# A change to a kernel

A Trainium2 kernel in raw Bass. Each change is traced through the code before it is run; then its result is given, and at the end why.

## The inputs

From the reference program:

~~~python
kernel_name = 'mk_decoder_preln_d1_seqx_r8_495d3c'
~~~

The reference program's inputs, by name, type and shape:

~~~text
x: float32 [4, 256, 256]
ctx_512: float32 [4, 256, 64]
L0_attn_Wqkv: float32 [768, 256]
L0_attn_Wout: float32 [256, 256]
L0_xattn_Wq: float32 [64, 64]
L0_xattn_Wk: float32 [64, 64]
L0_xattn_gamma_raw: float32 []
L0_ffn_gate_w: float32 [256, 64]
L0_ffn_bias: float32 [64]
L0_ffn_w_gate: float32 [64, 256, 96]
L0_ffn_w_up: float32 [64, 256, 96]
L0_ffn_w_down: float32 [64, 96, 256]
L0_ffn_ws_gate: float32 [256, 96]
L0_ffn_ws_up: float32 [256, 96]
L0_ffn_ws_down: float32 [96, 256]
~~~

## The kernel

This version passes the check below. Parts that the changes do not touch are left out, as marked.

~~~python
from contextlib import ExitStack
import numpy as np
import concourse.bass as bass
from concourse import mybir
F32 = mybir.dt.float32
BF16 = mybir.dt.bfloat16
I32 = mybir.dt.int32
ALU = mybir.AluOpType
ACT = mybir.ActivationFunctionType
AX = mybir.AxisListType.X
P = 128
B, S, E = 4, 256, 256
T = B * S
NT = T // P
TPB = S // P
H, D = 16, 16
# ... lines 17 to 19 left out
NE, KE, FF = 64, 6, 96
NG, KG = 8, 4
# ... lines 22 to 28 left out
GROUPS = ((0, 2), (2, 4), (4, 6), (6, 8))
NG2 = len(GROUPS)
RA = 8
RP = 22
ROW = E + NE
QR = P // 4
LONG, REST = QR, CAP - QR
TPG = 3
NTL = NSM * TPG
TOP = 8 * T
# ... lines 39 to 47 stand in the diff
NQ = TPG
NS = NTL - NQ
WARM_IN, WARM = 10, 12
EPS = 1e-5
NEG = -1e30
TERMS_Q = (0, 0, 0, 1, 1, 2)
TERMS_K = (0, 1, 2, 0, 1, 0)
KT = len(TERMS_Q) * D
HPC = P // D
STEPS = [(step[:-1] if step[0] not in "FGK" else step[0], int(step[-1] if step[0] not in "FGK" else step[1:])) for step in """
    A1a0 X00 X10 A1b0 X20 A1a1 F12 A1c0 A2a0 X21 A1b1 A2b0 F4 A1c1 A2c0 F8 X30 A2d0 MT0 A1a2 A2a1 F4 A1d0 F12 X31 A1b2
    A2b1 A1a3 A1d1 F5 U00 U10 F4 A2c1 F2 U20 U30 A2d1 A1c2 A2a2 U40 R0 F4 A2b2 U50 F1 A2c2 A1d2 A1b3 MS0 F5 A2d2 F7 MT1
# ... lines 60 to 66 stand in the diff
T_UNITS = [("T", 1, 0), ("T", 0, 0), ("T", 0, 1), ("T", 1, 1), ("T", 0, 2), ("T", 0, 3)]
AREAS = {"gen": [], "proj": [], "unit": [], "out": []}
# ... lines 69 to 79 stand in the diff
        AREAS["out"] += [(0, _b - 1), (1, _b - 1)]
    if _st[0] == "U":
        _n = int(_st[1])
        AREAS["unit"] += [(T_UNITS[_n], _b - 1)] * (_b >= 1) + [(S_UNITS[_n], _b)] * (_b < B)
AREAS["unit"] += [("sg", 0), ("sg", 1)]
AREAS["gen"] += [("turned", NG2 - 1), ("slots", 0)]
LOGITS = [("out" if ("D3b", n) in BESIDE else "gen", ("lg", n)) for n in range(NG2)]
def nth(area, name):
    return AREAS[area].index(name)
def decoder_kernel(nc, x, cosT, sinT, ctxT, wxT, wqkvT, woT, gamma, gate_w, bias, w_gu, w_dn, ws_gu, ws_dn, out):
    token_dram = nc.dram_tensor("token_rows", [T + 1, ROW], F32, kind="Internal").ap()
    z_dram = nc.dram_tensor("expert_rows", [T * 8, E], F32, kind="Internal").ap()
    with ExitStack() as ctx:
# ... lines 93 to 96 left out
        def sem(name):
            return ctx.enter_context(nc.semaphore(name))
        res = sb("res", [P, NT, E])
        rows = sb("rows", [P, NT, ROW])
        x3 = rows[:, :, 0:E]
        share = rows[:, :, E:ROW]
        x3T = sb("x3T", [P, 2, T])
        adj = sb("adj", [P, NT, S])
        ring = sb("ring", [P, RA, 2, 2, 2, FF])
        ring_dn = sb("ring_dn", [P, RA, 2, E])
        identf = sb("identf", [P, P])
# ... lines 108 to 120 left out
        mv = sb("mv", [P, 3, TPB, 2])
        st6 = sb("st6", [P, TPB, 6])
        rstd = sb("rstd", [P, 3, TPB])
        srs = sb("srs", [P, TPB])
        gam = sb("gam", [P, 4])
        blank = sb("blank", [P, ROW])
        zero = blank[:, 0:E]
        cexp = sb("cexp", [P, 2])
        shift = sb("shift", [P, 3, TPB])
        grow = sb("grow", [P, TPB])
# ... lines 131 to 146 left out
        AT = "attention"
# ... lines 148 to 159 left out
        wo = cut(AT, 2, E)
        masks, masksT = cut(AT, P, dt=BF16), cut(AT, P, dt=BF16)
        sel = cut(AT, H, dt=BF16)
        late = ring[:, RA - 6:].rearrange("p r e c g f -> p (r e c g f)")[:, 0:H * S].bitcast(BF16).rearrange("p (a h s) -> p a h s", a=2, h=H)
# ... lines 164 to 173 left out
        onT = cut(AT, 2, S)
        rec = cut(AT, TPB, H)
        mix = otok
# ... lines 177 to 228 left out
        unit = pb("unit", [P, 2, 1024])
        proj = pb("proj", [P, 1024])
        gen = pb("gen", [P, 512])
# ... lines 232 to 238 left out
        table_out = sem("table_out")
        z_zeroed = sem("z_zeroed")
        ring_in = [sem(f"ring_in{i}") for i in range(RP)]
        gathered = [sem(f"gathered{i}") for i in range(NTL)]
        scattered = [sem(f"scattered{i}") for i in range(NY)]
        z_in = [sem(f"z_in{i}") for i in range(NZ)]
        out_done = [sem(f"out_done{i}") for i in range(NZ)]
        dve_step, act_step, pool_step = sem("dve_step"), sem("act_step"), sem("pool_step")
        full = {a: sem(f"{a}_full") for a in AREAS}
        free = {"gen": sem("gen_free"), "proj": sem("proj_free"), "out": sem("out_free"),
                "unit": [sem("unit_free0"), sem("unit_free1")]}
        ident_ready, pads_ready, const_ready, order_ready, pick_ready, moe_pads = (
            sem(n) for n in ("ident_ready", "pads_ready", "const_ready", "order_ready", "pick_ready", "moe_pads"))
# ... lines 252 to 257 stand in the diff
        x3_ready = sem("x3_ready")
        code_ready, share_ready, slots_ready = sem("code_ready"), sem("share_ready"), sem("slots_ready")
        sh_act = sem("sh_act")
        index_ready, weight_ready = sem("index_ready"), sem("weight_ready")
        xt_full, xt_free, gu_full, act_ready, hid_ready, ht_full, ht_free, y_full, y_free = (
            sem(n) for n in ("xt_full", "xt_free", "gu_full", "act_ready", "hid_ready", "ht_full", "ht_free",
                             "y_full", "y_free"))
        fin_ready, count_ready, hot_ready, last_full = (
            sem(n) for n in ("fin_ready", "count_ready", "hot_ready", "last_full"))
        def filled(eng, area, name):
            eng.wait_ge(full[area], nth(area, name) + 1)
        def emptied(eng, area, name):
            n = nth(area, name)
            if area == "unit":
                eng.wait_ge(free["unit"][n % 2], n // 2 + 1)
            else:
                eng.wait_ge(free[area], n + 1)
        def unit_free(name):
            return free["unit"][nth("unit", name) % 2]
        def unit_at(name):
            return unit[:, nth("unit", name) % 2, :]
        def gate_up_weights(p):
            s = p % RP
            if s < RA:
                return ring[:, s].rearrange("p e c g f -> p e c (g f)")
            return ring2[:, s - RA, 0:8 * FF].rearrange("p (e c n) -> p e c n", e=2, c=2)
# ... lines 284 to 295 stand in the diff
        block = ctx.enter_context(nc.Block())
        @block.sync
        def _(sp):
            xv = x.rearrange("(t p) e -> p t e", p=P)
            sp.dma_start(ctxs[0:DC, :], ctxT).then_inc(ctx_in, 16)
            sp.dma_start(wx[0:DC, :, 0:DC], wxT.rearrange("a k n -> k a n")).then_inc(ctx_in, 16)
            sp.dma_start(res[:, 0:TPB, :], xv[:, 0:TPB, :]).then_inc(x_in[0], 16)
            sp.dma_start(wqkv, wqkvT.rearrange("(c p) n -> p c n", p=P)).then_inc(wqkv_in, 16)
            sp.dma_start(cosb, cosT).then_inc(rope_in, 16)
            sp.dma_start(sinb, sinT).then_inc(rope_in, 16)
            sp.dma_start(gam[:, 0:1], gamma.to_broadcast((P, 1))).then_inc(gamma_in, 16)
            for b in range(1, B):
                sp.dma_start(res[:, TPB * b:TPB * b + TPB, :], xv[:, TPB * b:TPB * b + TPB, :]).then_inc(x_in[b], 16)
            sp.dma_start(wo, woT.rearrange("(c p) n -> p c n", p=P)).then_inc(wo_in, 16)
            sp.dma_start(gatew[:, :, :], gate_w.rearrange("(c p) n -> p c n", p=P)).then_inc(moe_in, 16)
            sp.dma_start(wsgu[:, :, :], ws_gu.rearrange("(c p) n -> p c n", p=P)).then_inc(moe_in, 16)
            sp.dma_start(wsdn[:, :], ws_dn).then_inc(moe_in, 16)
            sp.dma_start(biasb[:, :], bias.to_broadcast((P, NE))).then_inc(moe_in, 16)
            def ring_fill(p):
                sp.dma_start(gate_up_weights(p).rearrange("p e c n -> p (e c n)"), w_gu[p]).then_inc(ring_in[p % RP], 16)
                sp.dma_start(down_weights(p)[0:FF].rearrange("p e n -> p (e n)"), w_dn[p]).then_inc(ring_in[p % RP], 16)
            def stack(b, j):
                sp.wait_ge((part0, part1, part2)[j], b + 1)
                for a, dst, terms in ((0, qst, TERMS_Q), (1, kst, TERMS_K)):
                    src = parts[b % 2][:, j, 2 * a:2 * a + 2, :].rearrange("p c s -> p (c s)")
                    for n, term in enumerate(terms):
# ... lines 322 to 328 stand in the diff
                        filled(sp, "unit", (T_UNITS[-1], b - 3))
                    for j in range(3):
                        stack(b, j)
                    if b == B - 1:
                        sp.wait_ge(zero_ready, 1)
                        sp.dma_start(token_dram[T:T + 1], blank[0:1, :]).then_inc(table_out, 16)
# ... lines 335 to 348 stand in the diff
                ring_fill(p + RP)
            for s in range(NY):
                sp.wait_ge(scattered[s], 16 * len(range(s, NS, NY)))
            zv = z_dram.rearrange("(t p k) n -> t p k n", p=P, k=8)
            ov = out.rearrange("(t p) e -> t p e", p=P)
            def rows_in(i):
                t, cols = PIECES[i]
                sp.dma_start(zin[:, i % NZ, :, cols], zv[t, :, 0:KE, cols]).then_inc(z_in[i % NZ], 16)
            for i in range(NZ):
                rows_in(i)
            for i, (t, cols) in enumerate(PIECES):
                sp.wait_ge(fin_ready, i + 1)
# ... lines 361 to 366 left out
        def _(pe):
            mm = nc.tensor.matmul
            def claim(area, name):
                n = nth(area, name)
                if area == "unit":
                    if n >= 2:
                        pe.wait_ge(free["unit"][n % 2], n // 2)
                elif n >= 1:
                    pe.wait_ge(free[area], n)
            def context_projection(m):
                area, name, to = (("proj", ("QT", 0), proj), ("unit", ("KT", 0), unit_at(("KT", 0))))[m]
# ... lines 378 to 384 left out
            def similarity(u):
# ... lines 386 to 388 left out
                to = unit_at(("sim", u))
# ... lines 390 to 418 left out
            def s_unit(b, key):
# ... lines 420 to 422 left out
                for j in range(1024 // n):
                    h = 1024 // n * u + j
                    area = unit_at((key, b))[:, j * n:(j + 1) * n]
# ... lines 426 to 428 left out
            def t_unit(b, key):
# ... lines 430 to 432 left out
                for j in range(1024 // w):
                    h = 1024 // w * u + j
                    area = unit_at((key, b))[:, j * w:(j + 1) * w]
# ... lines 436 to 464 left out
            def units(n):
                def step(b):
# ... lines 467 to 470 left out
                    if b >= 1:
                        t_unit(b - 1, T_UNITS[n])
                    if b < B:
                        s_unit(b, S_UNITS[n])
                    if b >= 1 and n >= 3:
                        pv(b - 1, n - 3)
                return step
            def last_outputs(b):
# ... lines 479 to 490 stand in the diff
                for t in range(TPB):
                    for hg in range(4):
                        last = nc.tensor.transpose(proj[:, (4 * t + hg) * P:(4 * t + hg + 1) * P], oT[:, hg, t * P:(t + 1) * P], identf[:, :])
                last.then_inc(full["proj"], 1)
            def heads_by_dim(b):
                claim("gen", ("onT", b))
                emptied(pe, "proj", ("otok", b))
                for c in range(2):
                    for t in range(TPB):
# ... lines 500 to 515 stand in the diff
                last.then_inc(full["gen"], 1)
            def router(b):
                area, to = LOGITS[b][0], outp if ("D3b", b) in BESIDE else gen
                claim(*LOGITS[b])
                emptied(pe, "gen", ("x3T", b))
                pe.wait_ge(moe_in, 64)
                for t in range(TPB):
                    for c in range(2):
                        g = TPB * b + t
                        last = mm(to[:, t * NE:(t + 1) * NE], x3T[:, c, g * P:(g + 1) * P], gatew[:, c, :], start=(c == 0), stop=(c == 1))
                last.then_inc(full[area], 1)
# ... lines 527 to 533 left out
            def turn_codes(n):
                claim("gen", ("turned", n))
                pe.wait_ge(code_ready, n + 1)
                for t in range(*GROUPS[n]):
                    at, to = NE * (n < NG2 - 1 and t >= HALF), (t - GROUPS[n][0]) * P
                    last = mm(gen[at:at + NE, to:to + P], code[:, t, :], identf[:, :], start=True, stop=True, tile_position=(0, at))
                last.then_inc(full["gen"], 1)
            def slots_by_tile():
                claim("gen", ("slots", 0))
                pe.wait_ge(slots_ready, 2)
                for q in range(4):
                    to = gen[QR * q:QR * q + QR, 0:NTL].rearrange("p (g k) -> p g k", k=TPG)
# ... lines 546 to 631 left out
            for t in range(NT):
                to = tail_area[t][:, 0:E]
# ... lines 634 to 639 left out
        def _(sc):
            steps = [0]
            act_fn = nc.scalar.activation
# ... lines 643 to 649 left out
            def similarity(u):
                of = unit_at(("sim", u))
                for h in range(2):
                    if u == 0 and h == 0:
                        sc.wait_ge(sim_first, 1)
                    else:
                        filled(sc, "unit", ("sim", u))
                    t = 4 * u + TPB * h
                    nc.scalar.copy(simS[:, t:t + TPB, :].rearrange("p t s -> p (t s)"), of[:, TPB * S * h:TPB * S * (h + 1)]).then_inc(sim_ready, 1)
            def gates(u):
                if u == 0:
                    sc.wait_ge(gamma_in, 16)
                    act_fn(gam[:, 1:2], gam[:, 0:1], ACT.Sigmoid).then_inc(gamma_sig, 1)
                act_fn(adj[:, 4 * u:4 * u + 4, :].rearrange("p t s -> p (t s)"), unit_at(("sim", u)), ACT.Sigmoid,
# ... lines 664 to 670 stand in the diff
            def rows_of(b):
                return res[:, TPB * b:TPB * b + TPB, :]
            def norm1(b):
                if b >= 2:
                    filled(sc, "gen", ("xnT", b - 2))
                spread(xn[:, b % 2], rows_of(b), "ln1", b).then_inc(xn_ready, 1)
# ... lines 677 to 687 stand in the diff
                nc.scalar.copy(xnT[:, b % 2].rearrange("p c s -> p (c s)"), gen[:, :]).then_inc(free["gen"], 1)
            def values(b):
                filled(sc, "gen", ("v", b))
                if b == 0:
                    sc.wait_ge(vaug_ready, 1)
                if b >= 3:
                    filled(sc, "out", (1, b - 3))
                nc.scalar.copy(vaug[:, b % 3, :, :, 0:D], gen[:, :].rearrange("p (t h d) -> p t h d", t=TPB, h=H)).then_inc(free["gen"], 1)
            def first_part(b):
                sc.wait_ge(roped, b + 1)
                if b >= 2:
                    sc.wait_ge(stack_in[b - 2], 16 * 2 * len(TERMS_Q))
# ... lines 700 to 734 left out
            def scores(b):
                if b == 0:
                    filled(sc, "gen", ("v", B - 1))
                area, of = LOGITS[b][0], outp if ("D3b", b) in BESIDE else gen
                filled(sc, *LOGITS[b])
                act_fn(score[:, TPB * b:TPB * b + TPB, :], of[:, 0:TPB * NE].rearrange("p (t e) -> p t e", t=TPB), ACT.Sigmoid).then_inc(free[area], 1)
            def copy_codes(n):
                filled(sc, "gen", ("turned", n))
                t0, t1 = GROUPS[n]
                if n == NG2 - 1:
                    ins = act_fn(late_codes[0:NE, LISTED:], gen[0:NE, 0:TPB * P], ACT.Copy, scale=-1.0)
                for at, u0, u1 in ((0, t0, min(t1, HALF)), (NE, max(t0, HALF), t1)) if n < NG2 - 1 else ():
                    if u0 < u1:
                        ins = act_fn(early[at:at + NE, (u0 % HALF) * P:(u0 % HALF + u1 - u0) * P],
                                     gen[at:at + NE, (u0 - t0) * P:(u1 - t0) * P], ACT.Copy, scale=-1.0)
                ins.then_inc(free["gen"], 1)
            def shared_silu(n):
                filled(sc, "unit", ("sg", n))
                act_fn(ssh[0:FF, n * 512:(n + 1) * 512], unit_at(("sg", n))[0:FF, 0:512], ACT.Silu).then_inc(sh_act, 1)
            run = {"X0": lambda b: copy_queries(), "X2": similarity, "X3": gates,
                   "A1a": norm1, "D2": mixing, "N": moe_input, "A1b": norm_dims, "A1d": values, "A2b": first_part, "A2d": second_part, "ME": last_outputs,
                   "D1d": output_dims, "D3a": x3_dims, "D3b": scores, "P": copy_codes, **{f"U{n}": exponentials(n) for n in range(6)}}
            for stage, b in STEPS:
# ... lines 758 to 763 stand in the diff
            for m in range(NB + 3):
                if 0 <= m - 1 < NB:
                    n = m - 1
                    k = len(BUNDLES[n])
                    sc.wait_ge(gu_full, n + 1)
                    if n >= 2:
                        sc.wait_ge(hid_ready, n - 1)
                    gates = unit[:, 1, (n % 2) * 512:(n % 2) * 512 + k * E].rearrange("p (j w) -> p j w", j=k)
                    act_fn(act[:, n % 2, 0:k, :], gates[:, :, 0:FF], ACT.Silu).then_inc(act_ready, 1)
                if 0 <= m - 3 < NB:
                    n = m - 3
                    sc.wait_ge(y_full, n + 1)
# ... lines 776 to 784 left out
        def _(gp):
            steps = [0]
            def link(ins):
                steps[0] += 1
                ins.then_inc(pool_step, 1)
                gp.wait_ge(pool_step, steps[0])
            pool = nc.gpsimd
            link(pool.memset(cexp[:, 0:1], -0.5))
            link(pool.memset(identf[:, :], 0.0))
            pool.affine_select(out=identf[:, :], in_=identf[:, :], compare_op=ALU.not_equal, fill=1.0,
                               base=0, pattern=[[-1, P]], channel_multiplier=1).then_inc(ident_ready, 1)
            gp.wait_ge(ident_ready, 1)
# ... lines 797 to 802 stand in the diff
                pool.tensor_scalar(nmean[:, :], mv[:, k, :, 0], -1.0, None, ALU.mult)
                link(pool.tensor_scalar(srs[:, :], mv[:, k, :, 1], EPS, None, ALU.add))
                link(pool.tensor_tensor(rstd[:, k, :], srs[:, :], cexp[:, 0:1].broadcast_to((P, TPB)), ALU.pow))
                if kind == "ln2":
                    link(pool.tensor_scalar(rstd[:, k, :], rstd[:, k, :], gam[:, 2:3], None, ALU.mult))
                    link(pool.tensor_scalar(grow[:, :], rstd[:, k, :], 1.0, None, ALU.add))
                pool.tensor_tensor(shift[:, k, :], nmean[:, :], rstd[:, k, :], ALU.mult).then_inc(norm_ready, 1)
                gp.wait_ge(norm_ready, n + 1)
            def constants():
                link(pool.memset(vaug.rearrange("p a t h d -> p (a t h d)"), 0.0))
                pool.memset(vaug[:, :, :, :, D:D + 1].rearrange("p a t h o -> p (a t h) o"), 1.0).then_inc(vaug_ready, 1)
                gp.wait_ge(vaug_ready, 1)
# ... lines 815 to 823 left out
                for j in range(3):
                    end = pool.affine_select(out=sel, in_=sel, compare_op=ALU.not_equal, fill=1.0, base=-16 * j,
# ... lines 826 to 835 left out
            def moe_constants():
                link(pool.memset(owner[:, :, :], 1.0))
                for k, step, size, first in ((0, QR, QR, 0), (1, QR, QR, P), (2, REST, REST, 0)):
                    of = owner[:, k, :]
# ... lines 840 to 877 left out
                pool.memset(cand[:, :, NE:], 3 * NEG).then_inc(pick_ready, 1)
            last_token = gp.to_reg(T)
            last_row = gp.to_reg(T * 8 - 1)
            run = {"V": routing_constants, "A1a": lambda b: inverse_root("ln1", b), "A2a": times_sin, "A2b": rope_sum, "A2c": first_rest, "A2d": third_part,
                   "D1e": lambda b: inverse_root("ln2", b), "D2": lambda b: inverse_root("ln3", b)}
            for stage, b in STEPS:
                if (stage, b) == ("X0", 0):
# ... lines 885 to 894 stand in the diff
                                        in_offset=bass.IndirectOffsetOnAxis(ap=slot_from[:, i:i + 1], axis=0),
                                        bounds_check=last_token, oob_is_err=False).then_inc(gathered[i], 16)
            def scatter(i):
                gp.wait_ge(y_free, i + 1)
                pool.indirect_dma_start(out=z_dram, out_offset=bass.IndirectOffsetOnAxis(ap=slot_row[:, i:i + 1], axis=0),
                                        in_=y_at(i), in_offset=None, bounds_check=last_row,
                                        oob_is_err=False).then_inc(scattered[i % NY], 16)
            gp.wait_ge(index_ready, 1)
            gp.wait_ge(table_out, 16 * (B + 1))
            for i in range(LEAD):
                gather(i)
            gp.wait_ge(z_zeroed, 16 * NT)
# ... lines 907 to 911 left out
        def _(ve):
            steps = [0]
            v = nc.vector
            def mark(ins):
                steps[0] += 1
                ins.then_inc(dve_step, 1)
                return steps[0]
            def need(n):
                ve.wait_ge(dve_step, n)
            def link(ins):
                need(mark(ins))
            def adjacency():
                rounds = (TOPA - 1) // 8
                col = (TOPA - 1) % 8
                for t in range(0, NT, 2):
# ... lines 927 to 940 left out
                    for i in range(2):
                        need(last[i])
                        ins = v.scalar_tensor_tensor(adj[:, t + i, :], simS[:, t + i, :], best[:, i, col:col + 1], adj[:, t + i, :], ALU.is_ge, ALU.mult)
                        if i == 0:
                            end = mark(ins)
# ... lines 946 to 956 left out
            def stats(kind, b, src):
                k = int(kind[2]) - 1
                if NORMS.index((kind, b)):
                    ve.wait_ge(var_ready, NORMS.index((kind, b)))
                ends = [mark(v.bn_stats(st6[:, t, :], src[:, t, :])) for t in range(TPB)]
                if kind == "ln1" and b:
                    ve.wait_ge(xn_ready, b)
                if kind == "ln3" and b:
                    ve.wait_ge(x3_ready, b)
                for t in range(TPB):
                    need(ends[t])
                    ins = v.bn_aggr(mv[:, k, t, :], st6[:, t, :])
                ins.then_inc(var_ready, 1)
# ... lines 970 to 977 left out
            def rows_of(b):
                return res[:, TPB * b:TPB * b + TPB, :]
            def adj_of(b):
                return adj[:, TPB * b:TPB * b + TPB, :]
# ... lines 982 to 984 left out
            def rope_products(b):
# ... lines 986 to 990 left out
                ins = v.stream_shuffle(qks.rearrange("p m s -> p (m s)"), proj[:, :], [i ^ HPC for i in range(32)])
                if b == 0:
                    done = mark(ins)
                else:
                    ins.then_inc(shuffled, 1)
                v.tensor_tensor(qkc, pv, cosb.unsqueeze(1).broadcast_to((P, 4, S)), ALU.mult).then_inc(free["proj"], 1)
# ... lines 997 to 1018 left out
                    v.tensor_copy(nmT, genb[:, 0:S]).then_inc(free["gen"], 1)
            def maxima(i):
                def step(b):
                    if b == B:
                        return
                    key = S_UNITS[i]
                    _, t, u = key
                    n = P * (t + 1)
                    c = 1024 // n
                    filled(ve, "unit", (key, b))
                    v.tensor_reduce(nmax[:, t, c * u:c * u + c], unit_at((key, b)).rearrange("p (h k) -> p h k", k=n), axis=AX,
                                    op=ALU.max, negate=True).then_inc(unit_free((key, b)), 1)
                return step
            def shift_parts(b):
                if b == B:
                    return
                emptied(ve, "unit", (S_UNITS[-1], b))
                emptied(ve, "unit", (S_UNITS[-2], b))
                if b >= 1:
                    filled(ve, "gen", ("mT", b - 1))
                link(v.tensor_copy(nmp[:, :, 0:H], nmax))
                link(v.tensor_tensor(nmr, nmax, nmp[:, :, 0:H], ALU.subtract))
# ... lines 1041 to 1048 stand in the diff
                link(v.reciprocal(rec, ov[:, :, :, D]))
                if b >= 1:
# ... lines 1051 to 1069 stand in the diff
                ts = slice(t0, t1)
                gs = slice(t0 * NG, t1 * NG)
                if n == 0:
                    ve.wait_ge(stack_in[B - 1], 16 * 2 * len(TERMS_Q))
                    filled(ve, "gen", ("v", B - 1))
                    ve.wait_ge(pick_ready, 1)
                emptied(ve, *LOGITS[n])
                done = mark(v.tensor_tensor(sbias[:, ts], score[:, ts], biasb[:, :].unsqueeze(1).broadcast_to((P, nt, NE)), ALU.add))
# ... lines 1078 to 1100 left out
                done = mark(v.tensor_tensor(gsum[:, ts, 0:NG], tg(hi3), tg(lo3), ALU.add))
                yield
                need(done)
                for t in range(t0, t1):
                    done = mark(v.max(gtop[:, t, :], gsum[:, t, 0:NG]))
                    yield
                need(done)
                done = mark(v.tensor_copy(gpick[:, ts, 0:KG], gtop[:, ts, 0:KG]))
                yield
                need(done)
                for t in range(t0, t1):
                    done = mark(v.match_replace(gout[:, t, :], gpick[:, t, :], gsum[:, t, :], -NEG))
                    yield
                need(done)
                done = mark(v.tensor_scalar(gpen[:, ts], gout[:, ts, 0:NG], -NEG / 10, NEG, ALU.is_lt, ALU.mult))
                yield
                need(done)
                done = mark(v.tensor_tensor(cand[:, ts, 0:NE].rearrange("p t (g j) -> p t g j", g=NG),
# ... lines 1119 to 1122 left out
                for t in range(t0, t1):
                    done = mark(v.max(etop[:, t, :], cand[:, t, 0:NE]))
                    yield
                need(done)
                done = mark(v.tensor_copy(epick[:, ts, 0:KE], etop[:, ts, 0:KE]))
                yield
                need(done)
                for t in range(t0, t1):
                    done = mark(v.match_replace(eout[:, t, :], epick[:, t, :], cand[:, t, :], -NEG))
                    yield
                need(done)
                done = mark(v.tensor_scalar(chosen[:, ts], eout[:, ts, 0:NE], -NEG / 10, None, ALU.is_ge))
# ... lines 1135 to 1145 left out
                for t in range(t0, t1):
                    ins = v.scalar_tensor_tensor(code[:, t, :], rank[:, t, :], code0[:, t:t + 1], chosen[:, t, :], ALU.subtract, ALU.mult)
# ... lines 1148 to 1151 left out
                done = mark(v.reciprocal(wsum[:, ts], wsum[:, ts]))
# ... lines 1153 to 1185 left out
                v.tensor_scalar(slot_row[:, :], gen[:, 0:NTL], -1.0, float(TOP), ALU.mult, ALU.add).then_inc(free["gen"], 1)
# ... lines 1187 to 1192 left out
            def route_next(n):
# ... lines 1194 to 1197 left out
            def shared_hidden(n):
                ve.wait_ge(sh_act, n + 1)
                cols = slice(n * 512, (n + 1) * 512)
                v.tensor_tensor(hsh[0:FF, cols], ssh[0:FF, cols], unit_at(("sg", n))[0:FF, 512:1024], ALU.mult).then_inc(unit_free(("sg", n)), 1)
            def slot_weights(g):
                for i in range(TPG * g, TPG * g + TPG):
                    ve.wait_ge(gathered[i], 16)
                own = xg[:, TPG * g:TPG * g + TPG, E + EPG * g:E + EPG * g + EPG]
                need(mark(v.tensor_tensor(wpick, own, owner[:, :, :], ALU.mult)))
                v.reduce_sum(wslot[:, TPG * g:TPG * g + TPG], wpick, axis=AX).then_inc(weight_ready, 1)
                ve.wait_ge(weight_ready, g + 1)
            def one_hot(q):
                if q == 0:
                    ve.wait_ge(count_ready, 1)
                v.tensor_scalar(hot[:, q, :], count, slot_token[:, q:q + 1], None, ALU.is_equal).then_inc(hot_ready, 1)
# ... lines 1213 to 1219 stand in the diff
                if stage == "G":
                    route_some(b)
                if stage == "D1a":
                    while at_tile[0] < TPB * (b + 1):
                        fill(1)
                if stage in run:
                    run[stage](b)
# ... lines 1227 to 1232 left out
            for m in range(NB + 3):
                if m < NB:
# ... lines 1235 to 1241 left out
                    for j, i in enumerate(BUNDLES[m]):
                        src = unit[:, 0, at + j * E:at + (j + 1) * E]
                        if kinds[j] == 2:
                            for u in range(2):
                                half = slice(REST * u, REST * u + REST)
                                ins = v.tensor_copy(xgX[:, (i // TPG) % 2, u].rearrange("p c (q s) -> p (c q) s", q=4)[:, :, half],
                                                    src.rearrange("p (a s) -> p a s", s=QR)[:, :, half])
                        elif 2 in kinds or len(kinds) == 1:
                            ins = v.tensor_copy(xgT[:, m % 2, j].rearrange("p c s -> p (c s)"), src)
                        elif j == 1:
                            ins = v.tensor_copy(xgT[:, m % 2].rearrange("p j c s -> p (j c s)"), unit[:, 0, at:at + 2 * E])
# ... lines 1253 to 1261 left out
                if 0 <= m - 2 < NB:
# ... lines 1263 to 1267 left out
                    for j, i in enumerate(BUNDLES[n]):
                        src = outp[0:FF, j * P:(j + 1) * P]
                        if kinds[j] == 2:
                            for u in range(2):
                                half = slice(REST * u, REST * u + REST)
                                ins = v.tensor_copy(hidX[0:FF, (i // TPG) % 2, u].rearrange("p (q s) -> p q s", s=QR)[:, :, half],
                                                    src.rearrange("p (q s) -> p q s", s=QR)[:, :, half])
                        elif 2 in kinds or len(kinds) == 1:
                            ins = v.tensor_copy(hidT[0:FF, n % 2, j], src)
                        elif j == 1:
                            ins = v.tensor_copy(hidT[0:FF, n % 2].rearrange("p j s -> p (j s)"), outp[0:FF, 0:2 * P])
# ... lines 1279 to 1285 left out
            for i, (t, cols) in enumerate(PIECES):
# ... lines 1287 to 1290 left out
                half = mark(v.tensor_tensor(z[:, 0:3, cols], z[:, 0:3, cols], z[:, 3:6, cols], ALU.add))
# ... lines 1292 to 1304 left out
def kernel(x, ctx_512, L0_attn_Wqkv, L0_attn_Wout, L0_xattn_Wq, L0_xattn_Wk, L0_xattn_gamma_raw, L0_ffn_gate_w, L0_ffn_bias,
# ... lines 1306 to 1314 left out
    ins = {
        "x": a(x).reshape(T, E),
        "cosT": cos, "sinT": sin,
        "ctxT": a(ctx_512).reshape(T, DC).T,
        "wxT": _np.stack([a(L0_xattn_Wq).T, a(L0_xattn_Wk).T]),
        "wqkvT": _np.concatenate([w.reshape(HPC, 2, D, E).transpose(1, 2, 0, 3).reshape(E, E) for w in wqk] + [a(L0_attn_Wqkv)[2 * E:]]).T,
# ... lines 1321 to 1331 left out
    for name, arr in ins.items():
        arr = _np.ascontiguousarray(arr)
        arrays[f"in_{name}"] = arr
        args.append(nc.dram_tensor(f"in_{name}", arr.shape, _mybir.dt.from_np(arr.dtype), kind="ExternalInput").ap())
    args.append(nc.dram_tensor("out_0", (T, E), _mybir.dt.float32, kind="ExternalOutput").ap())
# ... lines 1337 to 1339 left out
~~~

## The check

Each version is built for the chip and then run in the instruction-level simulator with its race detector on. The run must end, and the outputs must be finite and agree with the reference within bounds. A version can fail by a data race, a semaphore race, a deadlock, NaN or inf, wrong values, a read of memory that it has not written, or a refusal by the build. The simulator fills memory that was never written with NaN and refuses most reads of bytes that still belong to an earlier tile.

## Change 1, to the kernel above

~~~diff
--- before.py
+++ after.py
@@ -39,9 +39,9 @@
 BUNDLES = [(0,), (1,)] + [(i, i + 1) for i in range(2, NTL - 2, 2)] + [(NTL - 2,), (NTL - 1,)]
 NB = len(BUNDLES)
 HOME = [n for n, tiles in enumerate(BUNDLES) for _ in tiles]
-NY = 18
+NY = 12
 NZ = 8
-LEAD = 12
+LEAD = 16
 HALF = 3
 LISTED = 2 * CAP
 PIECES = [(t, slice(0, E)) for t in range(NT - 1)] + [(NT - 1, slice(0, E // 2)), (NT - 1, slice(E // 2, E))]
@@ -60,7 +60,7 @@
     F11 A1c3 U01 D1a0 A2a3 U11 ME0 F3 U21 F7 U31 F1 D1a1 U41 F6 U51 F5 MS1 A2b3 A1d3 A2c3 ME1 F1 MT2 F5 D1b0 D1c0 U02 F7
     D1d0 U12 A2d3 D1e0 U22 F5 U32 D20 U42 F1 D1a2 U52 F1 MS2 V0 F1 ME2 MT3 D1b1 F5 D1c1 N0 D3a0 F6 D3b0 G9 U03 D1d1 G7 U13
     F1 D1e1 G7 U23 G4 U33 D21 U43 F1 G5 G2 P0 U53 MS3 G5 N1 D3a1 ME3 MT4 D1b2 F4 D3b1 D1c2 R1 G1 U04 F3 G13 D1d2
-    F1 U14 G2 U24 F3 D1e2 G16 U34 G5 F5 P1 U44 D22 U54 ME4 D1b3 F12 D1c3 D1a3 N2 D3a2 D1d3 R2 D3b2 G10 D1e3 G8 D23 N3 G14 P2 K9 D3a3 D3b3
+    F1 U14 G2 U24 F3 D1e2 G5 U34 D22 G11 F5 P1 U44 N2 F7 U54 D3a2 ME4 D3b2 D1b3 F5 D1c3 D1a3 D1d3 R2 G14 D1e3 G2 D23 N3 G16 D3a3 D3b3 P2
     R3 MS4
 """.split()]
 S_UNITS = [("S", 0, 0), ("S", 0, 1), ("S", 1, 0), ("S", 1, 1), ("S", 1, 2), ("S", 1, 3)]
@@ -69,11 +69,12 @@
 USES = {"A1b": ("gen", "xnT"), "A1d": ("gen", "v"), "D1a": ("gen", "aT"), "D1d": ("gen", "onT"), "D1e": ("gen", "att"),
         "D3a": ("gen", "x3T"), "D3b": ("gen", "lg"), "X0": ("proj", "QT"), "X1": ("unit", "KT"), "X2": ("unit", "sim"), "A1c": ("proj", "qk"), "D1b": ("proj", "otok"),
         "P": ("gen", "turned")}
-BESIDE = (("D3b", B - 2), ("D3b", B - 1))
+BESIDE = (("D3b", B - 1),)
+LATE = B - 2
 NORMS = []
 for _st, _b in STEPS:
     if _st in USES:
-        AREAS["out" if (_st, _b) in BESIDE else USES[_st][0]].append((USES[_st][1], _b))
+        AREAS["out" if (_st, _b) in BESIDE else "unit" if (_st, _b) == ("D1a", B - 1) else "proj" if (_st, _b) == ("D1e", B - 1) else USES[_st][0]].append((USES[_st][1], _b))
     NORMS += {"A1a": [("ln1", _b)], "D1e": [("ln2", _b)], "D2": [("ln3", _b)]}.get(_st, [])
     if _st == "MT" and _b >= 1:
         AREAS["gen"] += [("mT", _b - 1)]
@@ -252,6 +253,8 @@
         zero_ready, ones_ready = sem("zero_ready"), sem("ones_ready")
         gamma_sig, gamma_ready, vaug_ready = sem("gamma_sig"), sem("gamma_ready"), sem("vaug_ready")
         var_ready, norm_ready, spread_ready = sem("var_ready"), sem("norm_ready"), sem("spread_ready")
+        norm_late, x3_last, att_half, mix_scaled = sem("norm_late"), sem("x3_last"), sem("att_half"), sem("mix_scaled")
+        var_late, root_ready = sem("var_late"), sem("root_ready")
         xn_ready, shuffled, sin_done, roped, part0, rest_ready, part1, part2 = (
             sem(n) for n in ("xn_ready", "shuffled", "sin_done", "roped", "part0", "rest_ready", "part1", "part2"))
         shift_ready, sim_first, sim_ready, adj_row = (sem(n) for n in ("shift_ready", "sim_first", "sim_ready", "adj_row"))
@@ -284,12 +287,27 @@
         def down_weights(p):
             s = p % RP
             return ring_dn[:, s] if s < RA else ring2[:, s - RA, 8 * FF:].rearrange("p (e n) -> p e n", e=2)
+        def attention_area(b):
+            return "proj" if b == B - 1 else "gen"
+        def attention_at(b, t):
+            return proj[:, 512 * t:512 * t + E] if b == B - 1 else gen[:, t * E:(t + 1) * E]
         def probs_at(key):
             return prob[:, T_UNITS.index(key), :]
         def y_at(i):
             return ymain[:, i % NY, :] if i % NY < 8 else yrest[:, i % NY - 8, :]
+        def x3_made(eng, b):
+            if b < B - 1:
+                eng.wait_ge(x3_ready, b + 1)
+            else:
+                eng.wait_ge(x3_last, 1)
+        def normed(eng, kind, b):
+            n = NORMS.index((kind, b)) + 1
+            if kind != "ln1" and b >= LATE:
+                eng.wait_ge(norm_late, n - NORMS.index(("ln2", LATE)))
+            else:
+                eng.wait_ge(norm_ready, n)
         def table_rows(eng, b):
-            eng.wait_ge(x3_ready, b + 1)
+            x3_made(eng, b)
             eng.wait_ge(share_ready, b + 1)
             to = token_dram[b * S:(b + 1) * S].rearrange("(t p) w -> p t w", p=P)
             eng.dma_start(to, rows[:, TPB * b:TPB * b + TPB, :]).then_inc(table_out, 16)
@@ -322,7 +340,9 @@
                         if term == j:
                             to = dst[b % 3][n * D:(n + 1) * D].rearrange("p (g c) s -> p g (c s)", c=2)
                             sp.dma_start(to, src).then_inc(stack_in[b], 16)
-            later = {("A2d", 1): range(0, 1), ("A2d", 2): range(1, RA - 6), ("D3a", 1): range(RA - 6, RA + 5), ("D3a", 3): range(RA + 5, RP)}
+            def fills(*pairs):
+                for p in pairs:
+                    ring_fill(p)
             for stage, b in STEPS:
                 if stage == "A2d":
                     if b >= 3:
@@ -335,14 +355,22 @@
                         zv = z_dram.rearrange("(t p k) n -> t p k n", p=P, k=8)
                         for t in range(NT):
                             sp.dma_start(zv[t, :, 0:KE, :], zero[:, :].unsqueeze(1).broadcast_to((P, KE, E))).then_inc(z_zeroed, 16)
-                if (stage, b) == ("D3a", 1):
+                if (stage, b) in (("A2d", 1), ("A2d", 2)):
+                    ring_fill(b - 1)
+                if (stage, b) == ("U5", 2):
+                    filled(sp, "unit", (T_UNITS[-1], 1))
+                    fills(RA, RA + 1, RA + 2)
+                if (stage, b) == ("U5", 3):
                     filled(sp, "unit", (T_UNITS[-1], 2))
+                    fills(*range(RA - 6, RA))
+                if (stage, b) == ("D1b", 3):
+                    filled(sp, "out", (1, 3))
                     sp.wait_ge(adj_row, B)
-                if (stage, b) == ("D3a", B - 1):
-                    filled(sp, "gen", ("att", B - 1))
-                for p in later.get((stage, b), ()):
-                    ring_fill(p)
-                if stage == "P":
+                    fills(RA + 3, RA + 4, *range(RA + 6, RP))
+                if (stage, b) == ("D1e", 3):
+                    filled(sp, "proj", ("att", B - 1))
+                    fills(RA + 5)
+                if stage == "P" and b < LATE:
                     table_rows(sp, b)
             for p in range(NP - RP):
                 sp.wait_ge(y_full, HOME[TPG * (p // PPG) + TPG - 1] + 1)
@@ -479,12 +507,13 @@
                 if b >= 1:
                     pv(b - 1, 3)
             def adjacency_turned(b):
-                claim("gen", ("aT", b))
+                area, to = ("unit", unit_at(("aT", b))) if b == B - 1 else ("gen", gen)
+                claim(area, ("aT", b))
                 pe.wait_ge(adj_row, b + 1)
                 for i in range(TPB):
                     for j in range(TPB):
-                        last = nc.tensor.transpose(gen[:, i * S + j * P:i * S + (j + 1) * P], adj[:, TPB * b + j, i * P:(i + 1) * P], identf[:, :])
-                last.then_inc(full["gen"], 1)
+                        last = nc.tensor.transpose(to[:, i * S + j * P:i * S + (j + 1) * P], adj[:, TPB * b + j, i * P:(i + 1) * P], identf[:, :])
+                last.then_inc(full[area], 1)
             def heads_by_token(b):
                 claim("proj", ("otok", b))
                 emptied(pe, "out", (1, b))
@@ -500,16 +529,19 @@
                         last = nc.tensor.transpose(gen[:, (2 * c + t) * P:(2 * c + t + 1) * P], otok[:, t, c * P:(c + 1) * P], identf[:, :])
                 last.then_inc(full["gen"], 1)
             def project_out(b):
-                claim("gen", ("att", b))
+                claim(attention_area(b), ("att", b))
                 emptied(pe, "gen", ("onT", b))
                 pe.wait_ge(wo_in, 16)
                 for t in range(TPB):
+                    to = attention_at(b, t)
                     for c in range(2):
-                        last = mm(gen[:, t * E:(t + 1) * E], onT[:, c, t * P:(t + 1) * P], wo[:, c, :], start=(c == 0), stop=(c == 1))
-                last.then_inc(full["gen"], 1)
+                        last = mm(to, onT[:, c, t * P:(t + 1) * P], wo[:, c, :], start=(c == 0), stop=(c == 1))
+                    if b == B - 1 and t == 0:
+                        last.then_inc(att_half, 1)
+                last.then_inc(full[attention_area(b)], 1)
             def transpose_x3(b):
                 claim("gen", ("x3T", b))
-                pe.wait_ge(x3_ready, b + 1)
+                x3_made(pe, b)
                 for c in range(2):
                     for t in range(TPB):
                         last = nc.tensor.transpose(gen[:, (2 * c + t) * P:(2 * c + t + 1) * P], x3[:, TPB * b + t, c * P:(c + 1) * P], identf[:, :])
@@ -664,7 +696,7 @@
                        scale=1.0 / (HC * (DC // HC) ** 0.5)).then_inc(unit_free(("sim", u)), 1)
             def spread(dst, src, kind, b):
                 k = int(kind[2]) - 1
-                sc.wait_ge(norm_ready, NORMS.index((kind, b)) + 1)
+                normed(sc, kind, b)
                 for t in range(TPB):
                     ins = act_fn(dst[:, t, :], src[:, t, :], ACT.Identity, bias=shift[:, k, t:t + 1], scale=rstd[:, k, t:t + 1])
                 return ins
@@ -677,11 +709,20 @@
             def mixing(b):
                 if b == 0:
                     sc.wait_ge(gamma_ready, 1)
-                sc.wait_ge(norm_ready, NORMS.index(("ln2", b)) + 1)
+                if b == B - 1:
+                    filled(sc, "gen", ("onT", b))
+                    emptied(sc, "unit", ("aT", b))
+                    sc.wait_ge(spread_ready, b)
+                    for t in range(TPB):
+                        act_fn(mix[:, t, :], adj[:, TPB * b + t, :], ACT.Copy, scale=gam[:, 3:4]).then_inc(mix_scaled, 1)
+                    return
+                normed(sc, "ln2", b)
                 for t in range(TPB):
                     ins = act_fn(mix[:, t, :], adj[:, TPB * b + t, :], ACT.Identity, bias=shift[:, 1, t:t + 1], scale=gam[:, 3:4])
                 ins.then_inc(spread_ready, 1)
             def moe_input(b):
+                if b == B - 1:
+                    return
                 spread(x3[:, TPB * b:TPB * b + TPB, :], rows_of(b), "ln3", b).then_inc(x3_ready, 1)
             def norm_dims(b):
                 filled(sc, "gen", ("xnT", b))
@@ -758,6 +799,7 @@
                 if stage in run:
                     run[stage](b)
             shared_silu(0)
+            table_rows(sc, LATE)
             table_rows(sc, B - 1)
             copy_codes(NG2 - 1)
             shared_silu(1)
@@ -797,6 +839,12 @@
             def inverse_root(kind, b):
                 n = NORMS.index((kind, b))
                 k = int(kind[2]) - 1
+                if kind != "ln1" and b >= LATE:
+                    late = n - NORMS.index(("ln2", LATE))
+                    gp.wait_ge(var_late, late + 1)
+                    gp.wait_ge({"ln2": spread_ready, "ln3": x3_ready}[kind], b)
+                    pool.tensor_tensor(rstd[:, k, :], srs[:, :], cexp[:, 0:1].broadcast_to((P, TPB)), ALU.pow).then_inc(root_ready, 1)
+                    return
                 gp.wait_ge(var_ready, n + 1)
                 if b >= 1:
                     gp.wait_ge({"ln1": xn_ready, "ln2": spread_ready, "ln3": x3_ready}[kind], b)
@@ -885,10 +933,10 @@
                     constants()
                 if stage in run:
                     run[stage](b)
-            gp.wait_ge(spread_ready, B)
+            gp.wait_ge(mix_scaled, TPB)
             pool.iota(count, pattern=[[1, T]], base=0, channel_multiplier=0, allow_small_or_imprecise_dtypes=True).then_inc(count_ready, 1)
             link(pool.memset(xgX.rearrange("p g v c s -> p (g v c s)"), 0.0))
-            filled(gp, "gen", ("att", B - 1))
+            filled(gp, "proj", ("att", B - 1))
             pool.memset(hidX, 0.0).then_inc(moe_pads, 1)
             def gather(i):
                 pool.indirect_dma_start(out=xg[:, i, :], out_offset=None, in_=token_dram,
@@ -1041,8 +1089,9 @@
                 link(v.tensor_copy(nmp[:, :, H:2 * H], nmr))
                 v.tensor_tensor(nmp[:, :, 2 * H:3 * H], nmr, nmp[:, :, H:2 * H], ALU.subtract).then_inc(shift_ready, 1)
             def add_transposed(b):
-                filled(ve, "gen", ("aT", b))
-                v.tensor_tensor(adj_of(b), adj_of(b), gen[:, :].rearrange("p (t e) -> p t e", t=TPB), ALU.add).then_inc(free["gen"], 1)
+                area, of, done = ("unit", unit_at(("aT", b))[:, 0:512], unit_free(("aT", b))) if b == B - 1 else ("gen", gen[:, :], free["gen"])
+                filled(ve, area, ("aT", b))
+                v.tensor_tensor(adj_of(b), adj_of(b), of.rearrange("p (t e) -> p t e", t=TPB), ALU.add).then_inc(done, 1)
             def head_average(b):
                 filled(ve, "proj", ("otok", b))
                 ov = proj[:, :].rearrange("p (t h d) -> p t h d", t=TPB, d=32)
@@ -1051,19 +1100,88 @@
                     filled(ve, "gen", ("onT", b - 1))
                 v.tensor_tensor(otok.rearrange("p t (h d) -> p t h d", d=D), ov[:, :, :, 0:D],
                                 rec.unsqueeze(3).broadcast_to((P, TPB, H, D)), ALU.mult).then_inc(free["proj"], 1)
+            def variance_shifted(kind, b):
+                n = NORMS.index((kind, b))
+                k = int(kind[2]) - 1
+                ve.wait_ge(var_ready, n + 1)
+                if (kind, b) == ("ln2", LATE):
+                    ve.wait_ge(norm_ready, n)
+                v.tensor_scalar(srs[:, :], mv[:, k, :, 1], EPS, None, ALU.add).then_inc(var_late, 1)
+            def inverse_root(kind, b):
+                n = NORMS.index((kind, b)) - NORMS.index(("ln2", LATE))
+                k = int(kind[2]) - 1
+                ve.wait_ge(root_ready, n + 1)
+                if kind == "ln3":
+                    ve.wait_ge(x3_ready, b)
+                elif b == LATE:
+                    ve.wait_ge(spread_ready, b)
+                if kind == "ln2":
+                    need(mark(v.tensor_scalar(rstd[:, k, :], rstd[:, k, :], gam[:, 2:3], None, ALU.mult)))
+                    mark(v.tensor_scalar(grow[:, :], rstd[:, k, :], 1.0, None, ALU.add))
+                v.scalar_tensor_tensor(shift[:, k, :], mv[:, k, :, 0], -1.0, rstd[:, k, :], ALU.mult, ALU.mult).then_inc(norm_late, 1)
+                normed(ve, kind, b)
             def attention_residual(b):
-                filled(ve, "gen", ("att", b))
-                v.tensor_tensor(rows_of(b), rows_of(b), gen[:, :].rearrange("p (t e) -> p t e", t=TPB), ALU.add).then_inc(free["gen"], 1)
-                emptied(ve, "gen", ("att", b))
-                stats("ln2", b, rows_of(b))
+                if b < B - 1:
+                    filled(ve, "gen", ("att", b))
+                    v.tensor_tensor(rows_of(b), rows_of(b), gen[:, :].rearrange("p (t e) -> p t e", t=TPB), ALU.add).then_inc(free["gen"], 1)
+                    emptied(ve, "gen", ("att", b))
+                    stats("ln2", b, rows_of(b))
+                else:
+                    ve.wait_ge(var_ready, NORMS.index(("ln2", b)))
+                    ends = []
+                    for t in range(TPB):
+                        if t == 0:
+                            ve.wait_ge(att_half, 1)
+                        else:
+                            filled(ve, "proj", ("att", b))
+                        r = res[:, TPB * b + t, :]
+                        sum_ = v.tensor_tensor(r, r, attention_at(b, t), ALU.add)
+                        if t == 0:
+                            need(mark(sum_))
+                        else:
+                            sum_.then_inc(free["proj"], 1)
+                            emptied(ve, "proj", ("att", b))
+                        ends.append(mark(v.bn_stats(st6[:, t, :], r)))
+                    for t in range(TPB):
+                        need(ends[t])
+                        ins = v.bn_aggr(mv[:, 1, t, :], st6[:, t, :])
+                    ins.then_inc(var_ready, 1)
+                if b >= LATE:
+                    variance_shifted("ln2", b)
             def mixing(b):
-                ve.wait_ge(norm_ready, NORMS.index(("ln2", b)) + 1)
-                ve.wait_ge(spread_ready, b + 1)
+                if b >= LATE:
+                    inverse_root("ln2", b)
+                normed(ve, "ln2", b)
+                if b < B - 1:
+                    ve.wait_ge(spread_ready, b + 1)
+                    for t in range(TPB):
+                        r = res[:, TPB * b + t, :]
+                        end = mark(v.scalar_tensor_tensor(r, r, grow[:, t:t + 1], mix[:, t, :], ALU.mult, ALU.add))
+                    need(end)
+                else:
+                    ends = []
+                    for t in range(TPB):
+                        r = res[:, TPB * b + t, :]
+                        ends.append(mark(v.tensor_scalar(r, r, grow[:, t:t + 1], shift[:, 1, t:t + 1], ALU.mult, ALU.add)))
+                    for t in range(TPB):
+                        r = res[:, TPB * b + t, :]
+                        ve.wait_ge(mix_scaled, t + 1)
+                        need(ends[t])
+                        end = mark(v.tensor_tensor(r, r, mix[:, t, :], ALU.add))
+                    need(end)
+                stats("ln3", b, rows_of(b))
+                if b >= LATE:
+                    variance_shifted("ln3", b)
+            def moe_input(b):
+                if b >= LATE:
+                    inverse_root("ln3", b)
+                if b < B - 1:
+                    return
                 for t in range(TPB):
-                    r = res[:, TPB * b + t, :]
-                    end = mark(v.scalar_tensor_tensor(r, r, grow[:, t:t + 1], mix[:, t, :], ALU.mult, ALU.add))
-                need(end)
-                stats("ln3", b, rows_of(b))
+                    ins = v.tensor_scalar(x3[:, TPB * b + t, :], res[:, TPB * b + t, :], rstd[:, 2, t:t + 1], shift[:, 2, t:t + 1], ALU.mult, ALU.add)
+                    if t < TPB - 1:
+                        mark(ins)
+                ins.then_inc(x3_last, 1)
             def routing(n):
                 t0, t1 = GROUPS[n]
                 nt = t1 - t0
@@ -1213,7 +1331,7 @@
             pads()
             run = {"K": pick_some, "X1": lambda b: copy_keys(), "A1a": norm1_stats, "A2a": rope_products, "A2b": rope_sum, "A2c": first_rest, "A2d": third_part,
                    "MT": shifts_turned, "MS": shift_parts, "D1a": add_transposed, "D1c": head_average, "D1e": attention_residual,
-                   "D2": mixing, "R": route_next, **{f"U{n}": maxima(n) for n in range(6)}}
+                   "D2": mixing, "N": moe_input, "R": route_next, **{f"U{n}": maxima(n) for n in range(6)}}
             for stage, b in STEPS:
                 if stage == "F":
                     fill(b)
~~~

### Trace

**Step 1, hunks in order.**
- `NY` 18→12 (y ring, `scattered`) and `LEAD` 12→16.
- `STEPS`: `D22`, `N2`, `D3a2`, `D3b2` move earlier, `K9` goes, G counts change.
- `BESIDE` keeps only `("D3b", 3)`, `LATE = 2`, aT of batch 3 goes to `unit`, att of batch 3 to `proj`.
- Six semaphores are added. Helpers `attention_area`, `attention_at`, `x3_made`, `normed` appear.
- SP: ring fills are re-timed, and table rows only for b<2.
- PE: `adjacency_turned`, `project_out`, `transpose_x3`.
- ACT: `normed`, a new `mixing(3)`, no `moe_input(3)`, `table_rows(sc, 2)`.
- Pool: short late `inverse_root`, `mix_scaled` wait, att wait on `proj`.
- DVE: `add_transposed`, `variance_shifted`, `inverse_root`, split residual, mixing and `moe_input`.

**Step 2, area numbering.** Unit entries: KT and sim 0, 1 make 3, U at b=0 adds 6, b=1..3 adds 36, b=4 adds 6, so ("aT", 3) is n=51, half 1. `claim` waits `free["unit"][1]` >= 25, which entry 49 meets. DVE increments half 1, and `emptied` waits for 26. sg 0 is 52 (half 0), sg 1 is 53 (half 1). sg 1 claims after `free[1]` >= 26, the aT release. The halves of sg are swapped from before; all printed users go through `unit_at` and `unit_free`. The PE waits before expert work are left out. Proj is QT, four qk, four otok, then att at n=9: claim waits 9, release makes 10. One increment comes, from the t=1 add. Both agree.

**Step 3, PSUM banks of att 3.** `proj[:, 512 * t:512 * t + E]` puts t=0 in proj's first bank and t=1 in the second, 2 KiB apart. DVE reads t=0 after `att_half`, which sits on the last matmul of t=0, while PE writes the other bank. Could the two engines meet in one bank? Not with that stride. The t=1 read waits `filled(ve, "proj", ("att", b))`. Each start=True clears only its own bank.

**Step 4, late norm indices.** NORMS is ln1 0..3, ln2_0, ln3_0, ln2_1, ln3_1, then ln2_2 at 8, ln3_2 at 9, ln2_3 at 10, ln3_3 at 11. `A1a3` comes long before. `norm_late` counts are 1, 2, 3, 4. `norm_ready` stops at 8, and `normed` never asks it for more.

**Step 5, `srs`.** Is it overwritten while Pool still reads? For ln2_2 DVE waits `norm_ready` 8, all of Pool's older uses. For ln3_2 it has passed `root_ready` 1 in `mixing(2)`. For ln2_3 it has passed `root_ready` 2 in `moe_input(2)`, since `N2` precedes `D1e3`. For ln3_3, `root_ready` 3 in `mixing(3)`. Each write has the earlier `pow` behind it.

**Step 6, `rstd`, `grow`, `shift`, `mv`.** Pool writes `rstd[:, 1]` after `var_late`. The DVE reads for grow and shift at b=2 are behind `normed(ve, ...)` and `need(end)`, both before `variance_shifted("ln2", 3)`. The gamma product is waited on by `need(mark(...))` before its readers. `grow` itself is only marked, but the shift instruction follows it in the DVE's strict FIFO and carries the waited increment. `shift[:, 1]` is read by ACT in `mixing(2)`; DVE waits `spread_ready` 3 there before rewriting it. `rstd[:, 2]` and `shift[:, 2]` wait `x3_ready` 3 at b=3, ACT's last read. `mv[:, k]` has only DVE readers, finished before each rewrite.

**Step 7, a cycle in D22/N2?** DVE D22 waits `root_ready` 1; Pool needs `var_late` 1 (DVE, D1e2) and `spread_ready` 2. DVE sends `norm_late` 1, ACT mixes and sends `spread_ready` 3, DVE goes on. N2: Pool's ln3_2 waits `x3_ready` 2, sent at N1. DVE sends `norm_late` 2, ACT sends `x3_ready` 3. No circle forms.

**Step 8, code before P1.** PE stops at P1 for `code_ready` 2, and DVE's D1c3 then needs PE's D1b3. Does routing(1) finish in time? Slices before P1: 1+13+2+5+11 = 32, against 37 before. Group 0 had 34 before P0. Parts of `routing` are left out, so its exact yields cannot be counted. Group 2 gets 14+2+16 = 32 before P2, the same as the old 10+8+14. The printed yields for two tiles are about 14, plus the hidden ones. This stays a residual doubt.

**Step 9, `mixing(3)`.** ACT writes `mix`, which is `otok`. PE's read of otok ends at `filled(sc, "gen", ("onT", b))`; DVE's read of mix(2) was waited on before it wrote otok for batch 3. `adj` is complete at `emptied(sc, "unit", ("aT", b))`. DVE reads `mix[:, t]` after `mix_scaled` t+1. The values: res·grow + shift + gam·adj, the old sum. Copy with a pointer scale is an ordinary scale operand per the Trainium skill's page on ScalarE, which allows a `[128,1]` pointer. The `x3` of batch 3 is x·rstd + shift, with -mean·rstd in shift: the same formula.

**Step 10, waits on reduced counters.** `spread_ready` now ends at 3, and Pool waits `mix_scaled` 2 instead. `x3_ready` ends at 3; printed readers use `x3_made` or b. Is `count` or `xgX` now written too early? The old wait implied att 3 was read; the new one does not. `hidX` still waits for att. Where count and xgX lie is left out.

**Step 11, ring fills.** Pairs 0, 1; 8, 9, 10; 2..7; 11, 12, 14..21; 13: all 22 once, before `p + RP`. Slots 2..7 hold `late`; its reader is over at T5 of batch 2. The ring2 slots alias attention cuts; 14..21 now wait only for `("out", (1, 3))` and `adj_row` 4, and only 13 for att. The cut map is left out. SP's U52 wait comes after the stack of A2d3, so no stack is held back.

**Step 12, tables, gen, y ring.** Table rows: 0 and 1 on SP, 2 and 3 on ACT, plus the zero row: 5×16 = `16 * (B + 1)`. The gen tail runs att2, turned1, x3T2, lg2, onT3, x3T3, turned2, turned3, slots, and each consumer meets its own in STEPS order. `LOGITS[2]` picks gen and `router`/`scores` pick gen through `BESIDE`. `scattered[i % NY]` and `y_at` follow NY; the writers' waits are left out. New semaphores are six and NY removes six. `K9` was the only K; draining of `pick_some` is left out.

**Step 13, weighing.** No printed line gives a fault. The riskiest new access is Pool's `pow` writing `rstd[:, 1]` beside DVE's readers, closed by `gp.wait_ge(var_late, late + 1)` behind `normed(ve, kind, b)`. Left over are possible faults only: early overwrites of attention space by fills or `xgX` (race), and a stall at P1. The forecast is a pass.

Verdict before the run: it passes the check (chance of passing: 77 in 100).

### Result

The version passed the check. It also gave the right result on a Trainium2 chip.

## Why change 1 passed

A near version failed with a data race:

~~~text
PsumBankConflict: PSUM bank conflict (core 0): DVE READ(gen) and the earlier PE WRITE(gen) both use PSUM bank 6, partitions 0-31, and nothing orders them: the earlier instruction is PE instruction #970 and engine DVE is only synchronized with PE instructions through #968.
Prior Instruction I-1435 :  PE Matmult out=[dt.float32@gen_set+256:[[512, 128], [1, 256]]] in=[dt.float32@arena_set+14592:[[31744, 128], [1, 256]], dt.float32@arena_set+30536:[[31744, 128], [1, 128]]] start_tensor_calc=False stop_tensor_calc=True tile_size=(128, 128) tile_position=(0, 0)  update:S[gen_full]++1
[cut]
~~~

From that version to this one (the hunks that bear on the fault; 2 others are left out):

~~~diff
--- before.py
+++ after.py
@@ -75,5 +75,5 @@
 for _st, _b in STEPS:
     if _st in USES:
-        AREAS["out" if (_st, _b) in BESIDE else "unit" if (_st, _b) == ("D1a", B - 1) else USES[_st][0]].append((USES[_st][1], _b))
+        AREAS["out" if (_st, _b) in BESIDE else "unit" if (_st, _b) == ("D1a", B - 1) else "proj" if (_st, _b) == ("D1e", B - 1) else USES[_st][0]].append((USES[_st][1], _b))
     NORMS += {"A1a": [("ln1", _b)], "D1e": [("ln2", _b)], "D2": [("ln3", _b)]}.get(_st, [])
     if _st == "MT" and _b >= 1:
@@ -288,4 +288,8 @@
             s = p % RP
             return ring_dn[:, s] if s < RA else ring2[:, s - RA, 8 * FF:].rearrange("p (e n) -> p e n", e=2)
+        def attention_area(b):
+            return "proj" if b == B - 1 else "gen"
+        def attention_at(b, t):
+            return proj[:, 512 * t:512 * t + E] if b == B - 1 else gen[:, t * E:(t + 1) * E]
         def probs_at(key):
             return prob[:, T_UNITS.index(key), :]
@@ -526,13 +530,14 @@
                 last.then_inc(full["gen"], 1)
             def project_out(b):
-                claim("gen", ("att", b))
+                claim(attention_area(b), ("att", b))
                 emptied(pe, "gen", ("onT", b))
                 pe.wait_ge(wo_in, 16)
                 for t in range(TPB):
+                    to = attention_at(b, t)
                     for c in range(2):
-                        last = mm(gen[:, t * E:(t + 1) * E], onT[:, c, t * P:(t + 1) * P], wo[:, c, :], start=(c == 0), stop=(c == 1))
+                        last = mm(to, onT[:, c, t * P:(t + 1) * P], wo[:, c, :], start=(c == 0), stop=(c == 1))
                     if b == B - 1 and t == 0:
                         last.then_inc(att_half, 1)
-                last.then_inc(full["gen"], 1)
+                last.then_inc(full[attention_area(b)], 1)
             def transpose_x3(b):
                 claim("gen", ("x3T", b))
@@ -1129,12 +1134,12 @@
                             ve.wait_ge(att_half, 1)
                         else:
-                            filled(ve, "gen", ("att", b))
+                            filled(ve, "proj", ("att", b))
                         r = res[:, TPB * b + t, :]
-                        sum_ = v.tensor_tensor(r, r, gen[:, t * E:(t + 1) * E], ALU.add)
+                        sum_ = v.tensor_tensor(r, r, attention_at(b, t), ALU.add)
                         if t == 0:
                             need(mark(sum_))
                         else:
-                            sum_.then_inc(free["gen"], 1)
-                            emptied(ve, "gen", ("att", b))
+                            sum_.then_inc(free["proj"], 1)
+                            emptied(ve, "proj", ("att", b))
                         ends.append(mark(v.bn_stats(st6[:, t, :], r)))
                     for t in range(TPB):
~~~

The change splits the batch 3 attention residual. `att_half` is incremented by the last matmul of t=0, so DVE adds that half while PE still writes t=1. The semaphore orders only the t=0 bytes. What keeps this right is `return proj[:, 512 * t:512 * t + E] if b == B - 1 else gen[:, t * E:(t + 1) * E]`: 512 fp32 are one 2 KiB bank, so the halves lie in two banks of `proj`. The t=1 read waits `filled(ve, "proj", ("att", b))`.

The near version had the same early increment but kept both halves in `gen`, one bank, at `gen[:, t * E:(t + 1) * E]`. Its message names a PE write at `gen_set+256`, the t=1 half, as #970, with DVE synchronized only through #968. With two matmuls per t, #968 is likely the one that carries `att_half`. The DVE read is likely the t=0 add; the message does not give its columns. Disjoint columns do not help.

The deciding rule is in the Trainium skill's PSUM page and in the message: two engines must be ordered per bank and quadrant, not per address. For the earlier batches, `gen` was and is protected because DVE waits `filled(ve, "gen", ("att", b))`, which follows all four matmuls.

The trace in hindsight. The forecast was right. Step 3 decided it: it asked whether the engines meet in one bank and closed that with the 512 stride, though step 13 ranked the `pow` write as riskier. Step 6 is false in "`mv[:, k]` has only DVE readers": Pool's kept path reads `mv[:, k, :, 0]` and `mv[:, k, :, 1]` for every ln1 and for ln2 and ln3 of batches 0 and 1. Before the late rewrites, `normed(ve, "ln2", b)` in `mixing(1)` and the `x3_ready` wait in `stats` order those reads. Recounted and right: entry 51, the 32 against 37 slices, 22 fills, five table writes, six semaphores. Step 8's "about 14" is loose: the printed `yield` lines of `routing` give 12 for two tiles. Steps 8, 10, 11 and 12 rested partly on left-out lines; the pass settles their doubts about the P1 stall and early overwrites for the simulator.

To carry over. When a semaphore is moved to half of a PSUM result so that VectorE can read while TensorE goes on, check that the two halves lie in different banks (or quadrants), not merely in different columns.
